# A change to a kernel

A Trainium2 kernel in raw Bass. Each change is traced through the code before it is run; then its result is given, and at the end why.

## The inputs

From the reference program:

~~~python
kernel_name = 'mk_vit_tower_d1_tok_img768_r4_0978e2'
~~~

The reference program's inputs, by name, type and shape:

~~~text
x: float32 [64, 3, 224, 224]
L0_tok_W: float32 [192, 768]
L0_tok_b: float32 [192]
L0_tok_class_token: float32 [1, 192]
L0_tok_pos_embed: float32 [197, 192]
L0_attn_w_qkv: float32 [192, 576]
L0_attn_w_proj: float32 [192, 192]
L0_attn_b_proj: float32 [192]
L0_ffn_router_w: float32 [8, 192]
L0_ffn_w1: float32 [8, 192, 768]
L0_ffn_b1: float32 [8, 768]
L0_ffn_w2: float32 [8, 768, 192]
L0_ffn_b2: float32 [8, 192]
~~~

## The kernel

This version passes the check below. Parts that the changes do not touch are left out, as marked.

~~~python
from contextlib import ExitStack
import numpy as np
import concourse.bass as bass
from concourse import mybir
F32 = mybir.dt.float32
F16 = mybir.dt.float16
BF16 = mybir.dt.bfloat16
U16 = mybir.dt.uint16
U32 = mybir.dt.uint32
I32 = mybir.dt.int32
ALU = mybir.AluOpType
ACT = mybir.ActivationFunctionType
AX = mybir.AxisListType
IMGS, CHANS, SIDE, NPATCH = 64, 3, 224, 14
PATCH = SIDE // NPATCH
SEQ = NPATCH * NPATCH + 1
D = 192
DIN = CHANS * PATCH * PATCH
KIN = DIN // 128
HEADS, DH = 12, 16
REACH = 6
TOKENS = IMGS * SEQ
WINDOWS, QUERIES, KEYS = 8, 30, 42
TRIO, QUADS = 3, 4
VKEYS, VCOLS = TRIO * KEYS, HEADS * (DH + 1)
SPAN = WINDOWS * QUERIES
ROWS = SPAN // 2
BLOCKS = -(-TOKENS // SPAN)
GROUPS = -(-BLOCKS // 2)
KEY_WIDTH = SPAN + 2 * REACH
H_RING, QK_RING, RING = 6, 3, 4
TAB_PARTS, TAB_ROWS = 110, 440
assert QUERIES + 2 * REACH == KEYS and TRIO * QUADS == HEADS and TAB_ROWS >= SEQ - 1 + SPAN
EXPERTS, FF = 8, 768
MF = FF // 128
WS = 64.0
EPS = 1e-5
MASKED = -1e30
CHOSEN = 2
NUMBER_AT = 2 * D
WEIGHT_AT = NUMBER_AT + 2
PAYLOAD = WEIGHT_AT + 2 * EXPERTS
BATCH = 384
PARTS = BATCH // 128
UPS = 4
REGION = TOKENS + BATCH
SPARE = EXPERTS * REGION
BATCHES = (CHOSEN * TOKENS + EXPERTS * (BATCH - 1)) // BATCH
HEAD = 11
EARLY_GROUP, EARLY_AT = 20, 51
EARLY_BLOCKS = 2 * (EARLY_GROUP + 1)
TWO_FROM, WIDE_FROM = 4, 9
LATE = BATCHES - HEAD
EARLY_STEPS, TABLE_STEPS = 23, 42
# ... lines 55 to 57 left out
THIRD_UP, THIRD_SHIFT = 171, 9
assert PARTS == 3 and all(n * THIRD_UP >> THIRD_SHIFT == n // 3 for n in range((TOKENS + BATCH) // 128 + 1))
STEPS, COUNTS_READ = 26, 13
PART_AT = (0, 5, 11, COUNTS_READ, STEPS)
STACK = [list(range(128)), list(range(128, 192)) + list(range(64)), list(range(64, 192))]
PRODUCTS = [(0, 0, 0), (1, 1, 0), (2, 2, 0), (0, 0, 1), (1, 1, 1)]
def need(eng, sem, value):
    if not isinstance(value, int) or value > 0:
        eng.wait_ge(sem, value)
def need_apart(eng, sem, value, met):
    eng.wait_ge(*met)
    eng.wait_ge(sem, value)
def pipeline(eng, body):
    for t in range(BLOCKS + 9):
        body(t)
def runs(t, behind):
    return behind <= t < BLOCKS + behind
def tile_rows(block, n):
    return max(0, min(ROWS, TOKENS - SPAN * block - ROWS * n))
def groups(t, behind):
    return (t - behind) // 2, (t - behind) % 2 == 0 and runs(t, behind)
PIECES = 3
PIECE_AT = [4, 5, 6, *range(9, BLOCKS, 2)][:PIECES * EXPERTS]
assert len(PIECE_AT) == PIECES * EXPERTS
def expert_piece(t):
    n = PIECE_AT.index(t) if t in PIECE_AT else None
    return (None, None) if n is None else divmod(n, PIECES)
def batch_pipeline(eng, body):
    with eng.Fori(0, (BATCHES - 2 - HEAD) // 4) as p:
        for k in range(HEAD, HEAD + 4):
            body(4 * p + k, k % 4, p + k // 4)
    for u in range(BATCHES - 2, BATCHES):
        body(u, u % 4, u // 4)
def vit_tower(nc, xt, w_embed, bias_tab, pos, w_qk, w_v, w_p, b_p, router, w1, b1, w2, b2,
              ident, band, above, numbers, token_no, fill, region_at, base_at, out):
    sorted_dram = nc.dram_tensor("sorted_scratch", (SPARE + BATCH, PAYLOAD), U16).ap()
    v_handle = nc.dram_tensor("v_scratch", (BLOCKS * SPAN + 2 * REACH, VCOLS), F32)
    v_dram = v_handle.ap()
    tab_dram = nc.dram_tensor("tab_scratch", (TAB_ROWS, D), F32).ap()
    with ExitStack() as ctx:
        def sb(name, shape, dt):
            return ctx.enter_context(nc.sbuf_tensor(name, shape, dt))
        def pb(name, shape, dt):
            return ctx.enter_context(nc.psum_tensor(name, shape, dt))
        def sem(name):
            return ctx.enter_context(nc.semaphore(name))
# ... lines 104 to 124 left out
        weights32["wr"] = sb("wr32", [128, 3, EXPERTS], F32)[:]
        wqk_both = sb("wqk_both", [128, 5 * D], F32)
        v_side = sb("v_side", [128, 5 * D // 2 + 3 * SPAN // 2 + 2 * VCOLS], F32)
        def three_two(both, cols):
            halves = both.bitcast(F16)
            return [halves[:, 0:3 * cols].rearrange("p (a c) -> p a c", a=3), halves[:, 3 * cols:].rearrange("p (a c) -> p a c", a=2)]
# ... lines 131 to 133 left out
        wqk, wv, wp, wr = weights16.values()
# ... lines 135 to 140 left out
        h1 = [sb(f"h1_{k}", [ROWS, 2, D], F32) for k in range(H_RING)]
        st1 = sb("st1", [ROWS, 2, 6], F32)
        mv1 = sb("mv1", [ROWS, 2, 2], F32)
        rs1 = sb("rs1", [ROWS, 2], F32)
        norm_side = sb("norm_side", [128, 4 * D], F32)
        xn1 = norm_side[0:ROWS, 0:2 * D].rearrange("p (n c) -> p n c", n=2)
# ... lines 147 to 163 left out
        def as_halves(space, m):
            return space.bitcast(F16).rearrange("p (m q) -> p m q", m=m)
# ... lines 166 to 189 left out
        xT2 = sb("xT2", [128, 2, 3, ROWS], F16)
# ... lines 191 to 195 left out
        logit = sb("logit", T8, F32)
# ... lines 197 to 203 left out
        near = pb("near", [128, 512], F32)
        token_bank = pb("token_bank", [128, 512], F32)
        far = pb("far", [128, 512], F32)
# ... lines 207 to 226 left out
        SENT, ADDED = 16 * 2 * CHOSEN, 16 * PARTS
        KDMA, VDMA = 16 * HEADS, 16 * TRIO
        def key_halves(h, block):
            chunk, at = (1, DH * h) if h < 8 else (2, 64 + DH * (h - 8))
            to = DH * (h % 8)
            return k_diag[to:to + DH, h], qk16[block % QK_RING][at:at + DH, chunk]
        def bank_of(u, m):
            if isinstance(u, int) and u < WIDE_FROM:
                return up[m % 2 if u >= TWO_FROM else 0]
            return up[m]
        def expert_of(eng, u):
            at = batch_expert[0:1, u:u + 1] if isinstance(u, int) else batch_expert[0:1, bass.ds(u, 1)]
            return eng.value_load(at, min_val=0, max_val=EXPERTS - 1)
        def last(u, back=0):
            return isinstance(u, int) and u >= BATCHES - 1 - back
        def nth_load(block):
            return 16 * (block // 2 + 1)
        block = ctx.enter_context(nc.Block())
        @block.sync
        def _(sp):
# ... lines 247 to 257 left out
            def load_tab(block):
                sp.dma_start(tab[block % 2][:], tab_dram[SPAN * block % SEQ:SPAN * block % SEQ + SPAN, :].rearrange("(n p) c -> p n c", n=2))\
                  .then_inc(s_tab[block % 2], 16)
            def load_band(block):
                sp.dma_start(band16[block % 2][:].rearrange("p n c -> p (n c)"), band[block]).then_inc(s_band[block % 2], 16)
# ... lines 263 to 273 left out
            def load(u, k):
                row = sp.value_load(batch_row[0:1, u:u + 1] if isinstance(u, int) else batch_row[0:1, bass.ds(u, 1)], min_val=0, max_val=SPARE)
                sp.dma_start(xT[k], sorted_dram[bass.ds(row, BATCH), 0:NUMBER_AT].bitcast(F16), transpose=True).then_inc(s_xT[k], 16)
                sp.dma_start(rows[k][:], sorted_dram[bass.ds(row, BATCH), NUMBER_AT:PAYLOAD].rearrange("(r p) c -> p r c", r=PARTS))\
                  .then_inc(s_rows[k], 16)
                sp.dma_start(bias2[k], b2[bass.ds(expert_of(sp, u), 1), :, :].rearrange("a p d -> (a p) d")).then_inc(s_rows[k], 16)
            def load_behind(u, k):
                need(sp, s["up_done"], MF * (u - 1))
                need(sp, s["meta_set"], u - 1)
                need(sp, s["biased"], u - 1)
                load(u + 2, (k + 2) % 4)
            def body(t):
                g, a = t - 2, t - 4
                if runs(t, 4):
# ... lines 288 to 290 left out
                    need(sp, s["scored"], 2 * a)
                    for h in range(8 if a < BLOCKS - 3 else HEADS):
                        sp.dma_start(*key_halves(h, a)).then_inc(s["k_diag_set"], 16)
                if runs(t, 3):
                    load_band(t - 3)
                if t == BLOCKS:
                    sp.wait_ge(s["table_step"], EARLY_STEPS)
                    for r in range(RING):
                        sp.wait_ge(s_sent[r], SENT * len(range(r, EARLY_BLOCKS, RING)))
                    sp.wait_ge(s["h1_set"], BLOCKS)
                    load(0, 0)
                if runs(t, 0) and t > 0:
                    need(sp, s["embedded"], t - 1)
                    sp.dma_start(patches[t % 2][:], xt[t]).then_inc(s_patch[t % 2], 16)
                    need(sp, s["h1_set"], t - 1)
                    load_tab(t)
                if runs(t, 2):
# ... lines 308 to 342 left out
            for e in range(EXPERTS):
                at = sp.value_load(end_i[0:1, e:e + 1], min_val=e * REGION, max_val=e * REGION + TOKENS)
                sp.dma_start(sorted_dram[bass.ds(at, BATCH), :].rearrange("(p r) c -> p r c", r=PARTS), fill_rows)\
                  .then_inc(s["filled"], 16)
            load_behind(WIDE_FROM - 1, (WIDE_FROM - 1) % 4)
# ... lines 348 to 353 left out
            def late(u, k, p):
                if not last(u, 1):
                    load_behind(u, k)
            batch_pipeline(sp, late)
        @block.gpsimd
        def _(pool):
# ... lines 360 to 369 left out
            pool.memset(v_diag[:], 0.0)
            pool.memset(v_rows[:], WS)
            pool.memset(k_diag[:], 0.0).then_inc(s["zero_mem"], 1)
            pool.memset(carrier[:], 0.0).then_inc(s["memory"], 1)
            def add_rows(u, k, p):
                pool.wait_ge(s["y_set"], u + 1)
                need(pool, s_added[1 - k % 2], ADDED * (2 * p + (k + 1) // 2))
                need(pool, s["carried"], u)
                if isinstance(u, int) and u == 0:
                    pool.wait_ge(s["memory"], 1)
                pool.tensor_tensor(carrier[:, 1:2], carrier[:, 0:1], carrier[:, 0:1], ALU.mult).then_inc(s["carried"], 1)
                for n in range(PARTS):
                    pool.indirect_dma_start(out=out, out_offset=bass.IndirectOffsetOnAxis(ap=token[k][:, n:n + 1], axis=0),
                                            in_=y[k % 2][:, n, :], in_offset=None, compute_op=ALU.add).then_inc(s_added[k % 2], 16)
            def rsqrt(mv, rs, number, n_th):
                pool.wait_ge(s["aggr" + number], n_th)
                pool.tensor_tensor(mv[:, :, 1], mv[:, :, 1], eps[0:ROWS, :], ALU.add).then_inc(s["var" + number], 1)
                pool.wait_ge(s["var" + number], n_th)
                need(pool, s["normed" + number], n_th - 1)
                pool.tensor_tensor(rs[:], mv[:, :, 1], half_pow[0:ROWS, :], ALU.pow).then_inc(s["rstd" + number], 1)
            def scatter(block, n):
                ring, rows = block // 2 % (RING // 2), tile_rows(block, n)
                for j in range(CHOSEN):
                    at = place[ring][0:rows, 2 * (block % 2) + n, j:j + 1]
                    pool.indirect_dma_start(out=sorted_dram, out_offset=bass.IndirectOffsetOnAxis(ap=at, axis=0),
                                            in_=payload[0:rows, 2 * (block % RING) + n, :], in_offset=None).then_inc(s_sent[block % RING], 16)
            def body(t):
# ... lines 397 to 399 left out
                if runs(t, 6):
                    pool.wait_ge(s["hi2"], b + 1)
                    at = 2 * (b % RING)
                    dst = payload[:, at:at + 2, :].bitcast(F16)
                    pool.tensor_tensor(dst[:, :, D:2 * D], xn2[:], dst[:, :, 0:D], ALU.subtract).then_inc(s["lo2"], 1)
                if t > BLOCKS + 1:
# ... lines 406 to 413 left out
                if runs(t, 0):
                    rsqrt(mv1, rs1, "1", f + 1)
                if t <= BLOCKS and runs(t, 9):
                    scatter(t - 9, 1)
                if runs(t, 0):
                    pool.wait_ge(s["hi1"], f + 1)
                    need(pool, s["turned1"], f)
                    pool.tensor_tensor(xs1[:, :, D:], xn1[:], xs1[:, :, 0:D], ALU.subtract).then_inc(s["lo1"], 1)
                if t < BLOCKS and runs(t, 5):
                    rsqrt(mv2, rs2, "2", d + 1)
# ... lines 424 to 438 left out
        def _(act):
# ... lines 440 to 443 left out
            for name, w in weights32.items():
                act.mul(weights16[name][0][:], w, WS).then_inc(s["weights"], 1)
            act.wait_ge(s["setup1"], 32)
            for row in (0, 32):
                act.mul(bp[row:row + 1, :], bp32[row:row + 1, :], WS).then_inc(s["weights"], 1)
            def pieces(bank):
                return bank[:].bitcast(F16)[:, 0:6 * ROWS].rearrange("p (n c r) -> p n c r", n=2, c=3)
            def gelu(u, k, m):
                if m == 0:
                    if isinstance(u, int) and u == 0:
                        act.wait_ge(s["table_step"], EARLY_STEPS)
                    act.wait_ge(s["meta_set"], u + 1)
                act.wait_ge(s["up_done"], MF * u + m + 1)
                need(act, s["lo_done"], MF // 2 * (u - 1) + m // 2 + 1)
                act.activation(act_out[:, m, :], bank_of(u, m), ACT.Gelu, bias=bias[k % 2][:, m:m + 1], scale=1.0 / WS).then_inc(s["gelu_done"], 1)
            def body(t):
                f, g, a, c, d, b = t, t - 1, t - 3, t - 4, t - 5, t - 6
                v = t - BLOCKS
                def early(*chunks):
                    for m in chunks:
                        if v >= 0:
                            gelu(v, v % 4, m)
# ... lines 466 to 480 left out
                def exponentials():
                    act.wait_ge(s["shifted"], 2 * (c + 1))
                    act.activation(flat, flat, ACT.Exp, scale=DH ** -0.5 / (WS * WS)).then_inc(s["exp_set"], 1)
                def high_routed():
                    act.wait_ge(s["normed2"], b + 1)
                    need(act, s_sent[b % RING], SENT * (b // RING))
                    at = 2 * (b % RING)
                    act.copy(payload[:, at:at + 2, 0:D].bitcast(F16), xn2[:]).then_inc(s["hi2"], 1)
                grp, due = groups(t, 8)
                def second_share():
                    act.wait_ge(s["step"], STEPS * grp + PART_AT[1] + 2)
                    act.activation(ratio[:], second[:], ACT.Exp).then_inc(s["weighed"], 1)
                def features():
                    act.wait_ge(s["turned1"], g + 1)
                    need(act, s["v_done"], g)
                    act.copy(xT1.rearrange("p c (n r) -> p n c r", n=2), pieces(token_bank)).then_inc(s["xT_set"], 1)
                def attended():
                    act.wait_ge(s["o_turned"], d + 1)
                    need(act, s["proj_done"], d)
                    act.copy(oT[:].rearrange("p c (x q) -> p c x q", q=QUERIES),
                             far[:].bitcast(F16)[:, 0:6 * 128].rearrange("p (c x r) -> p c x r", c=3, r=32)[:, :, :, 0:QUERIES]).then_inc(s["oT_set"], 1)
                def routed_features():
                    act.wait_ge(s["turned2"], b + 1)
                    need(act, s["routed"], b)
                    act.copy(xT2[:].rearrange("p n c r -> p (n c r)"), token_bank[:].bitcast(F16)[:, 0:6 * ROWS]).then_inc(s["xT2_set"], 1)
                def probabilities():
                    need(act, s["pv_done"], c)
                    for n in range(2):
                        act.wait_ge(s["prob_turned"], 2 * c + n + 1)
                        act.copy(pT[:, n].rearrange("p m q -> p (m q)"), scores[0:VKEYS, n, :]).then_inc(s["p_set"], 1)
                if v < 0:
# ... lines 512 to 523 left out
                    if runs(t, 4):
                        probabilities()
                else:
                    if runs(t, 1):
                        features()
                    if runs(t, 5):
                        attended()
                    early(1)
                    if runs(t, 4):
                        exponentials()
                    if due:
                        second_share()
                    if runs(t, 6):
                        high_routed()
                    early(2)
                    if runs(t, 4):
                        probabilities()
                    if runs(t, 6):
                        routed_features()
                    early(3)
                if runs(t, 6):
                    act.wait_ge(s["routed"], b + 1)
                    if b % 2 == 0:
                        need(act, s["marks_set"], b // 2)
                    at = 2 * (b % 2)
                    act.mul(logit[:, at:at + 2, :], far[0:ROWS, 0:2 * EXPERTS].rearrange("p (n e) -> p n e", n=2), 1.0 / WS)\
                       .then_inc(s["logit_set"], 1)
                if runs(t, 1):
                    act.wait_ge(s["qk_done"], g + 1)
                    need(act, s["scored"], 2 * (g - 2))
                    act.copy(qk16[g % QK_RING][:, :, 0, REACH:REACH + SPAN], qk[:, 0:3, 0:SPAN]).then_inc(s["qk_hi_set"], 1)
                    act.wait_ge(s["v_done"], g + 1)
                    need(act, s["v_out"], 16 * g)
                    if t == 1:
                        act.wait_ge(s["zero_mem"], 2)
                    act.copy(v_rows[:, :, :, 0:DH], token_bank[0:ROWS, 0:2 * D].rearrange("p (n x e) -> p n x e", n=2, e=DH)).then_inc(s["v_set"], 1)
                early(4, 5)
                if runs(t, 0):
                    act.wait_ge(s["normed1"], f + 1)
                    need(act, s["turned1"], f)
                    act.copy(xs1[:, :, 0:D], xn1[:]).then_inc(s["hi1"], 1)
                if runs(t, 5):
                    act.wait_ge(s["h2_set"], d + 1)
                    at = SPAN * d
                    if d < BLOCKS - 1:
                        act.dma_start(out[at:at + SPAN, :].rearrange("(n p) c -> p n c", n=2), h2[:]).then_inc(s["h2_out"], 16)
                    else:
                        for n in range(2):
                            rows = tile_rows(d, n)
                            act.dma_start(out[at + ROWS * n:at + ROWS * n + rows, :], h2[0:rows, n, :]).then_inc(s["h2_out"], 16)
                if piece == 0:
                    act.wait_ge(s["staged"], 32 * (e + 1))
                    act.mul(w1s[0][:, e, 0, :], stage1[:, 0, :], WS).then_inc(s["split_hi"], 1)
                if piece == 1:
                    act.mul(w1s[0][:, e, 1:3, :], stage1[:, 1:3, :], WS).then_inc(s["split_hi"], 1)
                if piece == 2:
                    act.mul(w2s[0][:, e], stage2[:], WS).then_inc(s["split_hi"], 1)
                if runs(t, 4):
                    act.wait_ge(s["norm_done"], c + 1)
# ... lines 583 to 588 left out
            def late(u, k, p):
                if not last(u):
                    for m in range(MF):
                        gelu(u + 1, k + 1, m)
# ... lines 593 to 595 left out
        def _(dve):
            dve.wait_ge(s["rows_in"], 32)
            dve.tensor_tensor(bias_rows, bias_rows, pos_rows, ALU.add).then_inc(s["tab_set"], 1)
            def statistics(h, st, mv, number, n_th):
                need(dve, s["rstd" + number], n_th - 1)
                for n in range(2):
                    ins = dve.bn_stats(st[:, n, :], h[:, n, :])
                ins.then_inc(s["stats" + number], 1)
                need_apart(dve, s["stats" + number], n_th, (s["rows_in"], 32))
                for n in range(2):
                    ins = dve.bn_aggr(mv[:, n, :], st[:, n, :])
                ins.then_inc(s["aggr" + number], 1)
            def normalise(h, mv, rs, xn, number, n_th):
                dve.wait_ge(s["rstd" + number], n_th)
                need(dve, s["lo" + number], n_th - 1)
                for n in range(2):
                    ins = dve.tensor_scalar(xn[:, n, :], h[:, n, :], mv[:, n, 0:1], rs[:, n:n + 1], ALU.subtract, ALU.mult)
                ins.then_inc(s["normed" + number], 1)
            def over_experts(x):
                return x[:].unsqueeze(2).to_broadcast(T8)
            def route_steps(grp, part):
                gk, ring, tiles = grp % 2, grp % (RING // 2), 2 * min(2, BLOCKS - 2 * grp)
                count = [PART_AT[part]]
                def then(ins):
                    count[0] += 1
                    ins.then_inc(s["step"], 1)
                    dve.wait_ge(s["step"], STEPS * grp + count[0])
                def choose(j):
                    then(dve.tensor_reduce(best[:], tmp[:], AX.X, ALU.max))
                    then(dve.tensor_tensor(chosen[j][:], tmp[:], over_experts(best), ALU.is_equal))
                ranks = rank[:].unsqueeze(1).to_broadcast(T8)
                if part == 0:
                    dve.wait_ge(s["logit_set"], min(2 * grp + 2, BLOCKS))
                    then(dve.tensor_reduce(top[:], logit[:], AX.X, ALU.max))
                    then(dve.tensor_tensor(logit[:], logit[:], over_experts(top), ALU.subtract))
                    then(dve.scalar_tensor_tensor(out=tmp[:], in0=logit[:], scalar=0.0, in1=ranks, op0=ALU.is_ge, op1=ALU.mult))
                    choose(0)
                if part == 1:
                    then(dve.scalar_tensor_tensor(out=logit[:], in0=chosen[0][:], scalar=MASKED, in1=logit[:], op0=ALU.mult, op1=ALU.add))
                    then(dve.tensor_reduce(second[:], logit[:], AX.X, ALU.max))
                    then(dve.tensor_tensor(tmp[:], logit[:], over_experts(second), ALU.is_ge))
                    then(dve.tensor_tensor(tmp[:], tmp[:], ranks, ALU.mult))
                    choose(1)
                    dve.tensor_tensor(marks[:], chosen[0][:], chosen[1][:], ALU.add).then_inc(s["marks_set"], 1)
                if part == 2:
                    dve.wait_ge(s["counted"], grp + 1)
                    old, new = region_end[gk], region_end[1 - gk]
                    then(dve.tensor_tensor(tmp[:], counts[:, 0:4, :], old[0:ROWS, :].unsqueeze(1).to_broadcast(T8), ALU.add))
                    then(dve.tensor_tensor(new[0:ROWS, :], counts[:, 4, :], old[0:ROWS, :], ALU.add))
                if part == 3:
                    for j in range(CHOSEN):
                        then(dve.tensor_tensor(scaled[j][:], chosen[j][:], tmp[:], ALU.mult))
                        then(dve.tensor_reduce(place_f[:, :, j], scaled[j][:], AX.X, ALU.add))
                    then(dve.tensor_scalar(place[ring][:, 0:tiles], place_f[:, 0:tiles], 0.0, None, ALU.add))
                    dve.wait_ge(s["weighed"], grp + 1)
                    then(dve.tensor_scalar(best[:], ratio[:], 1.0, None, ALU.add))
                    then(dve.reciprocal(best[:], best[:]))
                    then(dve.tensor_tensor(ratio[:], ratio[:], best[:], ALU.mult))
                    for j, share in enumerate((best, ratio)):
                        then(dve.scalar_tensor_tensor(out=scaled[j][:], in0=chosen[j][:], scalar=1.0, in1=over_experts(share),
                                                      op0=ALU.mult, op1=ALU.mult))
                    mine = payload[:, 4 * ring:4 * ring + tiles, :]
                    then(dve.tensor_tensor(mine[:, :, WEIGHT_AT:PAYLOAD].bitcast(F32), scaled[0][:, 0:tiles], scaled[1][:, 0:tiles], ALU.add))
                    then(dve.tensor_scalar(mine[:, :, NUMBER_AT:WEIGHT_AT].bitcast(U32).rearrange("p n c -> p (n c)"), token_at[:, 0:tiles], 0.0, None, ALU.add))
                    then(dve.tensor_scalar(token_at[:], token_at[:], 2.0 * SPAN, None, ALU.add))
                assert count[0] == PART_AT[part + 1], count[0]
            steps = [0]
            def then(ins):
                steps[0] += 1
                ins.then_inc(s["table_step"], 1)
                dve.wait_ge(s["table_step"], steps[0])
            def table_parts(space, slots):
                sizes = [slots * (EXPERTS + 1), slots] + [2 * EXPERTS] * 4 + [EXPERTS + 2] * 2 + [EXPERTS] * 2
                at = [sum(sizes[:n]) for n in range(len(sizes) + 1)]
                return [space[:, i:j] for i, j in zip(at, at[1:])], space[:, at[2]:at[8]]
            def count_batches(space, ends, rounding, starts, slots):
                (_, _, *prefix, _, _, count, count_i), cleared = table_parts(space, slots)
                count_i = count_i.bitcast(I32)
                then(dve.memset(cleared, 0.0))
                then(dve.tensor_tensor(count, ends, starts[:, 0:EXPERTS], ALU.subtract))
                then(dve.tensor_scalar(count_i, count, float(rounding), None, ALU.add))
                then(dve.tensor_scalar(count_i, count_i, 7, None, ALU.logical_shift_right))
                then(dve.tensor_scalar(count_i, count_i, float(THIRD_UP), None, ALU.mult))
                then(dve.tensor_scalar(count_i, count_i, THIRD_SHIFT, None, ALU.logical_shift_right))
                then(dve.tensor_copy(prefix[0][:, EXPERTS:], count_i))
                for n in range(3):
                    then(dve.tensor_tensor(prefix[n + 1][:, EXPERTS:], prefix[n][:, EXPERTS:], prefix[n][:, EXPERTS - 2 ** n:2 * EXPERTS - 2 ** n], ALU.add))
            def list_batches(space, starts, first_slot, slots):
                MAP = [1, slots, EXPERTS + 1]
# ... lines 685 to 699 left out
            def count_early():
                dve.wait_ge(s["numbers_in"], 32)
                count_batches(table_space[0], region_end[(EARLY_GROUP + 1) % 2][0:1, :], 0, base[0], HEAD)
            def list_early():
                begins, full, taken = list_batches(table_space[0], base[0], 0, HEAD)
                taken = taken[:, 0:EXPERTS + 1]
                then(dve.tensor_scalar(taken[:, 0:EXPERTS], begins[:, 0:EXPERTS], -1.0, float(HEAD), ALU.mult, ALU.add))
                then(dve.scalar_tensor_tensor(out=taken[:, 0:EXPERTS], in0=taken[:, 0:EXPERTS], scalar=0.0, in1=full, op0=ALU.max, op1=ALU.min))
                then(dve.memset(taken[:, EXPERTS:], 0.0))
                then(dve.scalar_tensor_tensor(out=base[1], in0=taken, scalar=float(BATCH), in1=base[0], op0=ALU.mult, op1=ALU.add))
                assert steps[0] == EARLY_STEPS, steps[0]
            def meta(u, k, p):
                e = expert_of(dve, u)
                dve.wait_ge(s_rows[k], 32 * (p + 1))
                need(dve, s["gelu_done"], MF * (u - 1))
                dve.tensor_scalar(bias[k % 2][:], b1s[:, bass.ds(e, 1), :].rearrange("p a m -> p (a m)"), 0.0, None, ALU.add)
                dve.tensor_scalar(weight[k][:], rows[k][:, :, WEIGHT_AT - NUMBER_AT:].bitcast(F32)[:, :, bass.ds(e, 1)].rearrange("p n a -> p (n a)"),
                                  0.0, None, ALU.add)
                dve.tensor_copy(token[k][:], rows[k][:, :, 0:WEIGHT_AT - NUMBER_AT].bitcast(U32).rearrange("p n a -> p (n a)"))\
                   .then_inc(s["meta_set"], 1)
            def split(u, k, j):
                m = slice(2 * j, 2 * j + 2)
                dve.wait_ge(s["gelu_done"], MF * u + 2 * j + 2)
                need(dve, s["down_done"], u - 1)
                dve.tensor_copy(g_hi[k % 2][:, m, :], act_out[:, m, :]).then_inc(s["hi_done"], 1)
                dve.wait_ge(s["hi_done"], MF // 2 * u + j + 1)
                dve.tensor_tensor(g_lo[k % 2][:, m, :], act_out[:, m, :], g_hi[k % 2][:, m, :], ALU.subtract).then_inc(s["lo_done"], 1)
            WIDE = [128, PARTS, D]
            def add_bias(u, k):
                dve.wait_ge(s["down_done"], u + 1)
                dve.scalar_tensor_tensor(out=y[k % 2], in0=down, scalar=1.0 / WS, in1=bias2[k].unsqueeze(1).to_broadcast(WIDE), op0=ALU.mult, op1=ALU.add)\
                   .then_inc(s["biased"], 1)
            def weigh(u, k):
                dve.wait_ge(s["biased"], u + 1)
                dve.tensor_tensor(y[k % 2], y[k % 2], weight[k][:].unsqueeze(2).to_broadcast(WIDE), ALU.mult).then_inc(s["y_set"], 1)
            def finish(u, k, p):
                need(dve, s_added[k % 2], ADDED * (2 * p + k // 2))
                if not last(u, 1):
                    meta(u + 2, (k + 2) % 4, p + (k + 2) // 4)
                add_bias(u, k)
                weigh(u, k)
            def body(t):
# ... lines 742 to 747 left out
                    list_batches(table_space[1], base[1], HEAD, LATE)
                    assert steps[0] == TABLE_STEPS, steps[0]
                if runs(t, 6):
                    normalise(h2, mv2, rs2, xn2, "2", b + 1)
                if v == 0:
                    dve.wait_ge(s["b1_in"], 16)
                    meta(0, 0, 0)
                if due:
                    route_steps(grp, 1)
                if v >= 0:
                    split(v, v % 4, 0)
                if runs(t, 0):
                    dve.wait_ge(s["embedded"], f + 1)
                    dve.wait_ge(s_tab[f % 2], nth_load(f))
                    dve.tensor_tensor(h1[f % H_RING][:], near[0:ROWS, 0:2 * D].rearrange("p (n c) -> p n c", n=2), tab[f % 2][:],
                                      ALU.add).then_inc(s["h1_set"], 1)
                    dve.wait_ge(s["h1_set"], f + 1)
                    statistics(h1[f % H_RING], st1, mv1, "1", f + 1)
                if runs(t, 0):
                    normalise(h1[f % H_RING], mv1, rs1, xn1, "1", f + 1)
                if t == 0:
                    for n, name in enumerate(weights32):
                        dve.wait_ge(s["weights"], n + 1)
                        hi, lo = weights16[name]
                        dve.scalar_tensor_tensor(out=lo[:], in0=weights32[name][:, 0:2, :], scalar=WS, in1=hi[:, 0:2, :],
                                                 op0=ALU.mult, op1=ALU.subtract)
                    dve.wait_ge(s["weights"], 6)
                    dve.scalar_tensor_tensor(out=bp[32:33, :], in0=bp32[32:33, :], scalar=WS, in1=bp[32:33, :],
                                             op0=ALU.mult, op1=ALU.subtract).then_inc(s["setup2"], 1)
                if due:
                    route_steps(grp, 2)
                    route_steps(grp, 3)
                    if grp == GROUPS - 1:
                        dve.tensor_copy(end_i, region_end[GROUPS % 2][0:1, :]).then_inc(s["end_set"], 1)
                if v >= 0:
                    split(v, v % 4, 1)
                if t == EARLY_AT - 2:
                    count_early()
                if t == EARLY_AT:
                    list_early()
                e, piece = expert_piece(t)
                if e is not None:
                    dve.wait_ge(s["split_hi"], PIECES * e + piece + 1)
                    if piece == 2:
                        ins = dve.scalar_tensor_tensor(out=w2s[1][:, e], in0=stage2[:], scalar=WS, in1=w2s[0][:, e], op0=ALU.mult, op1=ALU.subtract)
                    else:
                        ins = dve.scalar_tensor_tensor(out=w1s[1][:, e, piece, :], in0=stage1[:, piece, :], scalar=WS, in1=w1s[0][:, e, piece, :],
                                                       op0=ALU.mult, op1=ALU.subtract)
                    ins.then_inc(s["split_lo"], 1)
                if due_0:
                    route_steps(grp_0, 0)
                if runs(t, 1):
                    dve.wait_ge(s["qk_hi_set"], g + 1)
                    new, old = qk16[g % QK_RING], qk16[(g - 1) % QK_RING]
                    dve.tensor_tensor(new[:, :, 1, REACH:REACH + SPAN], qk[:, 0:3, 0:SPAN], new[:, :, 0, REACH:REACH + SPAN],
                                      ALU.subtract).then_inc(s["qk_main"], 1)
                    if g == 0:
                        dve.wait_ge(s["qk_main"], 1)
                        dve.tensor_copy(new[:, 1:3, :, REACH + SPAN:], new[:, 1:3, :, REACH:2 * REACH]).then_inc(s["qk_lo_set"], 1)
                    else:
                        dve.tensor_copy(new[:, 1:3, :, 0:REACH], old[:, 1:3, :, SPAN:SPAN + REACH])
                        dve.wait_ge(s["qk_main"], g + 1)
                        dve.tensor_copy(old[:, 1:3, :, REACH + SPAN:], new[:, 1:3, :, REACH:2 * REACH]).then_inc(s["qk_lo_set"], 1)
                if runs(t, 5):
                    dve.wait_ge(s["proj_done"], d + 1)
                    need(dve, s["h2_out"], 16 * d)
                    dve.scalar_tensor_tensor(out=h2[:].rearrange("p n c -> p (n c)"), in0=far[0:ROWS, 0:2 * D], scalar=1.0 / WS,
                                             in1=h1[d % H_RING][:].rearrange("p n c -> p (n c)"), op0=ALU.mult, op1=ALU.add).then_inc(s["h2_set"], 1)
                    dve.wait_ge(s["h2_set"], d + 1)
                    statistics(h2, st2, mv2, "2", d + 1)
# ... lines 818 to 851 left out
            def late(u, k, p):
                if not last(u):
                    for j in range(MF // 2):
                        split(u + 1, k + 1, j)
                finish(u, k, p)
            batch_pipeline(dve, late)
        @block.tensor
        def _(pe):
            def turn(src, dst, place):
                rows = src.shape[0]
                for n in range(2):
                    for c in range(3):
                        at = place(n, c)
                        ins = pe.transpose(dst[:, at:at + rows], src[:, n, 128 * c:128 * c + 128], ident16[0:rows, 0:rows])
                return ins
            def up_chunk(u, k, p, e, m):
                if m == 0:
                    pe.wait_ge(s_xT[k], 16 * (p + 1))
                if not isinstance(u, int) or u > WIDE_FROM:
                    pe.wait_ge(s["gelu_done"], MF * (u - 1) + m + 1)
                elif u == 0 and m == 0:
                    pe.wait_ge(s["h1_set"], BLOCKS)
                elif u < TWO_FROM or (u, m) == (TWO_FROM, 0):
                    pe.wait_ge(s["gelu_done"], MF * u + m)
                elif u < WIDE_FROM:
                    if (u, m) == (TWO_FROM, 1):
                        pe.wait_ge(s["p_set"], 2 * BLOCKS)
                    pe.wait_ge(s["gelu_done"], MF * u + m - 1)
                elif m == 0:
                    pe.wait_ge(s["gelu_done"], MF * u)
                elif m == 3:
                    pe.wait_ge(s["xT2_set"], BLOCKS)
                elif m == 4:
                    pe.wait_ge(s["logit_set"], BLOCKS)
                    pe.wait_ge(s["h2_set"], BLOCKS)
                elif m == 5:
                    pe.wait_ge(s["norm_done"], BLOCKS)
                    pe.wait_ge(s["step"], STEPS * (GROUPS - 1) + COUNTS_READ)
                for j, (c, w, h) in enumerate(PRODUCTS):
                    ins = pe.matmul(bank_of(u, m), w1s[h][:, bass.ds(e, 1), w, 128 * m:128 * m + 128].rearrange("p a c -> p (a c)"),
                                    xT[k][:, c, :], start=(j == 0), stop=(j == len(PRODUCTS) - 1))
# ... lines 893 to 908 left out
            def body(t):
# ... lines 910 to 917 left out
                def early(*chunks):
                    for m in chunks:
                        if v >= 0:
                            up_chunk(v, v % 4, v // 4, of_up, m)
                        if v > 0:
                            if v == 1 and m == 0:
                                pe.wait_ge(s["qk_main"], BLOCKS)
                            down_part(v - 1, (v - 1) % 4, of_down, m)
                if t == 0:
                    pe.wait_ge(s["first_in"], 16)
                if t == 1:
                    pe.wait_ge(s["zero_mem"], 2)
                    pe.wait_ge(s["setup2"], 2)
                def embed(n):
                    for x in range(KIN):
                        ins = pe.matmul(near[0:ROWS, n * D:n * D + D], patches[f % 2][:, x, n * ROWS:n * ROWS + ROWS],
                                        we[:, x, :], start=(x == 0), stop=(x == KIN - 1))
                    return ins
                if runs(t, 0):
                    pe.wait_ge(s_patch[f % 2], nth_load(f))
                    need(pe, s["h1_set"], f)
                    embed(0)
                    embed(1).then_inc(s["embedded"], 1)
                grp, counted = groups(t, 8)
                early(0)
                if runs(t, 1):
                    pe.wait_ge(s["lo1"], g + 1)
                    need(pe, s["v_set"], g)
                    turn(xs1, token_bank[:].bitcast(F16), lambda n, c: (3 * n + c) * ROWS).then_inc(s["turned1"], 1)
                if runs(t, 5):
                    pe.wait_ge(s["o_lo_set"], d + 1)
                    need(pe, s["h2_set"], d)
                    turn(os_, far[:].bitcast(F16), lambda n, c: (2 * c + n) * 128).then_inc(s["o_turned"], 1)
                early(1)
                if v > 0:
                    early(2)
                if runs(t, 4):
                    pe.wait_ge(s["exp_set"], c + 1)
                    for n in range(2):
                        for m in range(QUADS):
# ... lines 958 to 962 left out
                if counted:
# ... lines 964 to 966 left out
                    for n in range(5):
                        for i in range(min(n + 1, tiles)):
                            rows = tile_rows(2 * grp + i // 2, i % 2)
                            ins = pe.matmul(counts[:, n, :], (above16 if i == n else ones16)[0:rows, 0:ROWS], marks[0:rows, i, :],
                                            start=(i == 0), stop=(i == min(n, tiles - 1)))
                    ins.then_inc(s["counted"], 1)
                if runs(t, 6):
                    pe.wait_ge(s["lo2"], b + 1)
                    if runs(t, 1):
                        pe.wait_ge(s["xT_set"], g + 1)
                    else:
                        pe.wait_ge(s["v_set"], BLOCKS)
                        pe.wait_ge(s["xT2_set"], b)
                    slot_of = 2 * (b % RING)
                    turn(payload[:, slot_of:slot_of + 2, :].bitcast(F16), token_bank[:].bitcast(F16), lambda n, c: (3 * n + c) * ROWS)\
                        .then_inc(s["turned2"], 1)
                if runs(t, 1):
                    pe.wait_ge(s["xT_set"], g + 1)
                    need(pe, s["qk_main"], g)
                    for j in range(3):
                        for i, (x, w, half) in enumerate(PRODUCTS):
                            ins = pe.matmul(qk[:, j, 0:SPAN], wqk[half][:, w, 128 * j:128 * j + 128], xT1[:, x, :],
                                            start=(i == 0), stop=(i == len(PRODUCTS) - 1))
                    ins.then_inc(s["qk_done"], 1)
                early(3)
                if runs(t, 6):
                    pe.wait_ge(s["xT2_set"], b + 1)
                    if runs(t, 5):
                        pe.wait_ge(s["oT_set"], d + 1)
                    else:
                        pe.wait_ge(s["h2_set"], BLOCKS)
                    for n in range(2):
                        for j, (x, w, half) in enumerate(PRODUCTS):
                            ins = pe.matmul(far[0:ROWS, n * EXPERTS:(n + 1) * EXPERTS], xT2[:, n, x, :], wr[half][:, w, :],
                                            start=(j == 0), stop=(j == len(PRODUCTS) - 1))
                    ins.then_inc(s["routed"], 1)
                if runs(t, 1):
                    for n in range(2):
                        for j, (x, w, half) in enumerate(PRODUCTS):
                            ins = pe.matmul(token_bank[0:ROWS, n * D:n * D + D], xT1[:, x, n * ROWS:n * ROWS + ROWS], wv[half][:, w, :],
                                            start=(j == 0), stop=(j == len(PRODUCTS) - 1))
                    ins.then_inc(s["v_done"], 1)
                early(4)
                if runs(t, 5):
                    pe.wait_ge(s["oT_set"], d + 1)
                    if runs(t, 6):
                        pe.wait_ge(s["logit_set"], b + 1)
                    for n in range(2):
                        dst = far[0:ROWS, n * D:n * D + D]
                        pe.matmul(dst, ones16[:, 0:ROWS], bp[:], start=True, stop=False)
                        for j, (x, w, half) in enumerate(PRODUCTS):
                            ins = pe.matmul(dst, oT[:, x, n * ROWS:n * ROWS + ROWS], wp[half][:, w, :], start=False, stop=(j == len(PRODUCTS) - 1))
                    ins.then_inc(s["proj_done"], 1)
                early(5)
                if runs(t, 4):
                    pe.wait_ge(s["p_set"], 2 * (c + 1))
                    pe.wait_ge(s["v_in"], VDMA * (c + 1))
                    need(pe, s["norm_done"], c)
                    if counted:
                        pe.wait_ge(s["step"], STEPS * grp + COUNTS_READ)
                    for n in range(2):
                        for m in range(QUADS):
                            for w in range(4):
                                at = n * VCOLS + m * TRIO * (DH + 1)
                                values = v_diag[:, 4 * n + w, :].rearrange("p (r m e) -> p r m e", r=TRIO, m=QUADS)[:, :, m, :]
                                ins = pe.matmul(mixed[32 * w:32 * w + 32, at:at + TRIO * (DH + 1)].rearrange("p (r e) -> p r e", r=TRIO),
                                                pT[:, n, m, 32 * w:32 * w + 32], values, start=True, stop=True)
                    ins.then_inc(s["pv_done"], 1)
                if runs(t, 3):
# ... lines 1036 to 1040 left out
                    for n in range(2):
                        for j, (of_q, of_k) in enumerate(((0, 0), (1, 0), (0, 1))):
                            for chunk, heads in ((0, slice(0, 8)), (2, slice(8, HEADS))):
                                for w in range(4):
                                    at = QUERIES * (4 * n + w)
                                    dst = scores[32 * w:32 * w + 32, n, heads.start * KEYS:heads.stop * KEYS]
                                    ins = pe.matmul(dst.rearrange("p (h c) -> p h c", c=KEYS),
                                                    qk16[a % QK_RING][:, chunk, of_q, REACH + at:REACH + at + 32],
                                                    k_diag[:, heads, of_k, at:at + KEYS], start=False, stop=(j == 2 and chunk == 2))
                        ins.then_inc(s["scored"], 1)
            pipeline(pe, body)
            def up_product(u, k, p):
                e = expert_of(pe, u)
                for m in range(MF):
                    up_chunk(u, k, p, e, m)
            def down_product(u, k):
                e = expert_of(pe, u)
                for i in range(2 * PARTS):
                    down_part(u, k, e, i)
# ... lines 1060 to 1065 left out
            def late(u, k, p):
                if not last(u):
                    up_product(u + 1, (k + 1) % 4, p + (k + 1) // 4)
                down_product(u, k)
            batch_pipeline(pe, late)
def lay_out(x, L0_tok_W, L0_tok_b, L0_tok_class_token, L0_tok_pos_embed, L0_attn_w_qkv, L0_attn_w_proj,
# ... lines 1072 to 1079 left out
    def repeated(a):
        return np.asarray(a)[np.arange(TAB_ROWS) % SEQ].reshape(TAB_PARTS, -1)
    def stacked(w):
        return np.ascontiguousarray(np.asarray(w)[np.array(STACK)].transpose(1, 0, 2))
# ... lines 1084 to 1089 left out
    for block in range(BLOCKS):
        for n in range(2):
            start = SPAN * block + QUERIES * (4 * n + r // 32)
            key, query = start - REACH + c, start + r % 32
            near = (abs(key - query) <= REACH) & (key >= 0) & (key // SEQ == query // SEQ)
            seen[block, :, n] = near | (r % 32 >= QUERIES) | (query >= TOKENS)
    band = np.where(seen, f(0.0), f(MASKED)).view(np.uint32) >> 16
    fill = np.zeros((128, PARTS, PAYLOAD), np.uint16)
# ... lines 1098 to 1121 left out
def kernel(**inputs):
# ... lines 1123 to 1126 left out
    for name, a in lay_out(**inputs).items():
        a = np.ascontiguousarray(a)
        arrays[f"in_{name}"] = a
        args[name] = nc.dram_tensor(f"in_{name}", a.shape, mybir.dt.from_np(a.dtype), kind="ExternalInput").ap()
    args["out"] = nc.dram_tensor("out_0", (TOKENS + BATCH, D), F32, kind="ExternalOutput").ap()
# ... lines 1132 to 1135 left out
~~~

## The check

Each version is built for the chip and then run in the instruction-level simulator with its race detector on. The run must end, and the outputs must be finite and agree with the reference within bounds. A version can fail by a data race, a semaphore race, a deadlock, NaN or inf, wrong values, a read of memory that it has not written, or a refusal by the build. The simulator fills memory that was never written with NaN and refuses most reads of bytes that still belong to an earlier tile.

## Change 1, to the kernel above

~~~diff
--- before.py
+++ after.py
@@ -546,7 +546,7 @@
                     if b % 2 == 0:
                         need(act, s["marks_set"], b // 2)
                     at = 2 * (b % 2)
-                    act.mul(logit[:, at:at + 2, :], far[0:ROWS, 0:2 * EXPERTS].rearrange("p (n e) -> p n e", n=2), 1.0 / WS)\
+                    act.mul(logit[:, at:at + 2, :], (near if t < BLOCKS else far)[0:ROWS, 0:2 * EXPERTS].rearrange("p (n e) -> p n e", n=2), 1.0 / WS)\
                        .then_inc(s["logit_set"], 1)
                 if runs(t, 1):
                     act.wait_ge(s["qk_done"], g + 1)
@@ -763,8 +763,6 @@
                                       ALU.add).then_inc(s["h1_set"], 1)
                     dve.wait_ge(s["h1_set"], f + 1)
                     statistics(h1[f % H_RING], st1, mv1, "1", f + 1)
-                if runs(t, 0):
-                    normalise(h1[f % H_RING], mv1, rs1, xn1, "1", f + 1)
                 if t == 0:
                     for n, name in enumerate(weights32):
                         dve.wait_ge(s["weights"], n + 1)
@@ -794,6 +792,8 @@
                         ins = dve.scalar_tensor_tensor(out=w1s[1][:, e, piece, :], in0=stage1[:, piece, :], scalar=WS, in1=w1s[0][:, e, piece, :],
                                                        op0=ALU.mult, op1=ALU.subtract)
                     ins.then_inc(s["split_lo"], 1)
+                if runs(t, 0):
+                    normalise(h1[f % H_RING], mv1, rs1, xn1, "1", f + 1)
                 if due_0:
                     route_steps(grp_0, 0)
                 if runs(t, 1):
@@ -871,6 +871,7 @@
                     pe.wait_ge(s["gelu_done"], MF * (u - 1) + m + 1)
                 elif u == 0 and m == 0:
                     pe.wait_ge(s["h1_set"], BLOCKS)
+                    pe.wait_ge(s["logit_set"], BLOCKS - 6)
                 elif u < TWO_FROM or (u, m) == (TWO_FROM, 0):
                     pe.wait_ge(s["gelu_done"], MF * u + m)
                 elif u < WIDE_FROM:
@@ -936,6 +937,7 @@
                 if runs(t, 0):
                     pe.wait_ge(s_patch[f % 2], nth_load(f))
                     need(pe, s["h1_set"], f)
+                    need(pe, s["logit_set"], t - 6)
                     embed(0)
                     embed(1).then_inc(s["embedded"], 1)
                 grp, counted = groups(t, 8)
@@ -991,13 +993,15 @@
                 early(3)
                 if runs(t, 6):
                     pe.wait_ge(s["xT2_set"], b + 1)
-                    if runs(t, 5):
+                    if t < BLOCKS:
+                        pe.wait_ge(s["h1_set"], t + 1)
+                    elif runs(t, 5):
                         pe.wait_ge(s["oT_set"], d + 1)
                     else:
                         pe.wait_ge(s["h2_set"], BLOCKS)
                     for n in range(2):
                         for j, (x, w, half) in enumerate(PRODUCTS):
-                            ins = pe.matmul(far[0:ROWS, n * EXPERTS:(n + 1) * EXPERTS], xT2[:, n, x, :], wr[half][:, w, :],
+                            ins = pe.matmul((near if t < BLOCKS else far)[0:ROWS, n * EXPERTS:(n + 1) * EXPERTS], xT2[:, n, x, :], wr[half][:, w, :],
                                             start=(j == 0), stop=(j == len(PRODUCTS) - 1))
                     ins.then_inc(s["routed"], 1)
                 if runs(t, 1):
@@ -1009,7 +1013,7 @@
                 early(4)
                 if runs(t, 5):
                     pe.wait_ge(s["oT_set"], d + 1)
-                    if runs(t, 6):
+                    if t >= BLOCKS:
                         pe.wait_ge(s["logit_set"], b + 1)
                     for n in range(2):
                         dst = far[0:ROWS, n * D:n * D + D]
~~~

### Trace

1. The hunks, in order.
 - ACT `logit` reads `near` instead of `far` when t < BLOCKS.
 - DVE `normalise(h1...)` moves from just after the statistics to just after the expert piece, ahead of `route_steps(grp_0, 0)`.
 - PE `up_chunk(0, m=0)` gains `logit_set >= BLOCKS - 6`.
 - PE embed gains `need(pe, s["logit_set"], t - 6)`.
 - The PE router waits `h1_set >= t + 1` and writes `near` when t < BLOCKS.
 - The PE projection waits on `logit_set` only when t >= BLOCKS.

2. Numbers: TOKENS = 64*197 = 12608, SPAN = 240, BLOCKS = 53, ROWS = 120. The router handles b = t - 6, so `near` serves t = 6..52 (b = 0..46) and `far` serves t = 53..58.

3. Does the router overwrite embedded tokens that DVE still needs? At t = 6 `embed` fills `near` columns 0..383, and DVE reads them under `embedded >= 7` and posts `h1_set` 7. The router's `pe.wait_ge(s["h1_set"], t + 1)` asks for exactly 7. At t = 52 it asks for 53, the last value. This also keeps the PE write and the DVE read of that bank apart.

4. Does the next embed overwrite logits before ACT reads them? At t = 7 PE needs `logit_set` 1, which is b = 0; at t = 30 it needs 24, which is b = 23 from t = 29. At t = 6 the value is 0 and `need` emits nothing. DVE's next read of `near` follows that embed, so the ACT and DVE reads do not meet either. The PSUM page of the Trainium skill counts even two reads in one bank and quadrant as a collision; this chain orders them.

5. What follows the last logits in `near`? The `h1_set >= BLOCKS` wait indicates that the first up bank is `near`, though its definition is left out. `up_chunk(0, 0)` runs at t = 53 and waits `logit_set` 47, which is b = 46 from t = 52, so the last ACT read is covered.

6. Is `far` still ordered? For t < 53 it holds turned attention, read by ACT (`oT_set`), then the projection, read by DVE (`h2_set`). The projection waits `oT_set`, and the next turn waits `h2_set >= d`. At t = 53..57 the router waits `oT_set`, ACT reads, and the projection waits `logit_set >= b + 1`. At t = 58 the router waits `h2_set >= 53`. No pair is left open.

7. Accumulation bits: both router groups in `near` run to completion one after the other, each with its own `start`, and the embed starts afresh. No open group is cleared.

8. Do the new PE waits deadlock? DVE's h1 add at step t needs `embedded`, issued earlier on PE, and the table DMA. Ahead of it come `normalise(h2...)` and routing part 1, which ask nothing of PE's later work in step t. The embed at t asks for the logit value that the old projection awaited at t - 1.

9. Does the moved normalisation deadlock through the expert piece? ACT waits `normed1 >= f + 1` before its `split_hi` multiply, while DVE now waits `split_hi` before `normalise`. If both handled one piece in the same t, that would be a cycle. ACT's assignment of `piece` is left out. But ACT also waits `h2_set >= d + 1` before the multiply, and DVE posts that after the piece: at t = 5 the unchanged order would already be cyclic. So ACT takes the piece at an earlier step, whose normalisation is done, and the new order closes.

10. Among the other waits now ahead of `normalise`: `counted` comes from PE after `lo1 >= g + 1`, the previous block; `weighed` follows routing steps, behind nothing that needs this step's `normed1` in the printed ACT order. The t = 0 weight waits are fed before ACT's pipeline. None depends on this step's `normed1`.

11. Do the moved `rstd1` and `lo1` waits uncover a race? `xn1` is still guarded by `lo1 >= n_th - 1`. `mv1` is next rewritten by DVE itself, after its own wait on `stats1`, whose increment comes from a later DVE instruction than `normalise`, and Pool writes `rs1` only after `normed1`. Routing part 3's payload and place writes are ordered after old scatters through `s_sent`, `hi2`, `lo2`, `routed` and `logit_set`, independently of `normalise`.

12. New operands are legal: PE writes PSUM at partition 0, and ACT reads fp32 PSUM into SBUF. The riskiest access is the router's write into `near`, closed by `h1_set >= t + 1` and the embed's `logit_set >= t - 6`. The riskiest order is `split_hi` before `normalise`, closed by step 9. The forecast is a pass, with the unseen ACT lines as the residual doubt.

Verdict before the run: it passes the check (chance of passing: 86 in 100).

### Result

The version passed the check. It also gave the right result on a Trainium2 chip.

## Why change 1 passed

A near version failed with a data race:

~~~text
PsumBankConflict: PSUM bank conflict (core 0): PE WRITE(near) and the earlier Activation READ(near) both use PSUM bank 0, partitions 0-31, and nothing orders them: the earlier instruction is Activation instruction #909 and engine PE is only synchronized with Activation instructions through #908.
Prior Instruction I-6105 : ACT Activation wait:S[marks_set]>=23 out=[dt.float32@logit_set:[[32, 120], [1, 16]]] in=[dt.float32@near_set:[[512, 120], [1, 16]], 0, 0.015625, 0] func=ActivationFunctionType.Identity  update:S[logit_set]++1
[cut]
~~~

From that version to this one:

~~~diff
--- before.py
+++ after.py
@@ -872,4 +872,5 @@
                 elif u == 0 and m == 0:
                     pe.wait_ge(s["h1_set"], BLOCKS)
+                    pe.wait_ge(s["logit_set"], BLOCKS - 6)
                 elif u < TWO_FROM or (u, m) == (TWO_FROM, 0):
                     pe.wait_ge(s["gelu_done"], MF * u + m)
~~~

The weak place is the end of the loop, where `near` changes owner. For t < 53 the router's logits lie in `near` and ACT reads them. The last such read is b = 46 at t = 52. At t = 53, `up_chunk(0, 0)` writes its first bank. Its older wait, `h1_set >= BLOCKS`, covers only DVE's read of `near`: `h1_set` reaches 53 before the t = 52 router even writes. The added `pe.wait_ge(s["logit_set"], BLOCKS - 6)` asks for 47, which is posted by ACT's b = 46 instruction.

The near version lacks only that line. Its message names PE WRITE(near) against Activation #909, a [120, 16] read scaled by 0.015625 = 1/64 that waits `marks_set` >= 23. That wait is issued for b = 46, since 46 // 2 = 23. PE was synchronized only through #908. The PE instruction is cut from the message; it is likely the first up chunk, since the one differing line guards that write.

In the kernel before the change ACT read these logits from `far`, so the `h1_set` wait was enough. The rule is that two engines may not touch one bank and quadrant unordered. The PSUM page and the message agree on it. The full version also ran correctly on a chip.

The trace in hindsight. Step 5 decided it: it pairs the write at t = 53 with ACT's last read, b = 46 at t = 52, and closes the pair with `logit_set` 47. Step 5 inferred that the first up bank is `near`, its definition being left out; the message's "PE WRITE(near)" supports that. Step 12 named another write into `near` as riskiest, while the near version shows the break at step 5's place. Steps 9 and 10 rested partly on left-out ACT and PE lines; the pass settles their deadlock doubts in the simulator, and the correct chip run shows no hang there.

To carry over. When a change gives a PSUM bank a new reader on another engine, check the bank's next owner after the loop's last trip: a wait that covered the old reader need not cover the new one.
